# Re-timed side-job schedule, SP transfer order and shift-load semaphores in a hand-synchronised attention and FFN kernel

A Trainium2 kernel in raw Bass, reviewed for correctness before it was run.

## The reference

~~~python
import numpy as np
import jax
import jax.numpy as jnp
def _softmax(x, axis=-1):
    return jax.nn.softmax(x, axis=axis)
def _gelu(x):
    return jax.nn.gelu(x, approximate=True)
def _silu(x):
    return jax.nn.silu(x)
def _sigmoid(x):
    return jax.nn.sigmoid(x)
def _layernorm(x, axis=-1, eps=1e-05):
    m = jnp.mean(x, axis=axis, keepdims=True)
    v = jnp.var(x, axis=axis, keepdims=True)
    return (x - m) / jnp.sqrt(v + eps)
def _scatter_add(tgt, idx, src, axis=0):
    return tgt.at[idx].add(src)
def _segment_sum(src, seg, n):
    return jax.ops.segment_sum(src, seg, n)
kernel_name = 'mk_prb_d1_jaxref_r8_41c45a'
def setup_inputs(seed: int=0):
    np.random.seed(seed)
    _w = jnp.asarray
    def _L0_attn_setup():
        import jax, jax.numpy as jnp
        import numpy as np
        D_MODEL = 128
        NUM_HEADS = 16
        HEAD_DIM = D_MODEL // NUM_HEADS
        BATCH = 64
        SEQ = 64
        def _rope(x):
            B, S, D = x.shape
            half = D // 2
            inv_freq = 1.0 / 10000.0 ** (jnp.arange(half, dtype=jnp.float32) / half)
            ang = jnp.arange(S, dtype=jnp.float32)[:, None] * inv_freq[None, :]
            cos, sin = (jnp.cos(ang), jnp.sin(ang))
            xe, xo = (x[..., 0::2], x[..., 1::2])
            out_e = xe * cos - xo * sin
            out_o = xe * sin + xo * cos
            return jnp.stack([out_e, out_o], axis=-1).reshape(B, S, D)
        key = jax.random.key(seed)
        ks = jax.random.split(key, 9)
        s = 1.0 / np.sqrt(D_MODEL)
        return {'x': jax.random.normal(ks[0], (BATCH, SEQ, D_MODEL), dtype=jnp.float32), 'Wq': jax.random.normal(ks[1], (D_MODEL, D_MODEL), dtype=jnp.float32) * s, 'bq': jax.random.normal(ks[2], (D_MODEL,), dtype=jnp.float32) * s, 'Wk': jax.random.normal(ks[3], (D_MODEL, D_MODEL), dtype=jnp.float32) * s, 'bk': jax.random.normal(ks[4], (D_MODEL,), dtype=jnp.float32) * s, 'Wv': jax.random.normal(ks[5], (D_MODEL, D_MODEL), dtype=jnp.float32) * s, 'bv': jax.random.normal(ks[6], (D_MODEL,), dtype=jnp.float32) * s, 'Wo': jax.random.normal(ks[7], (D_MODEL, D_MODEL), dtype=jnp.float32) * s, 'bo': jax.random.normal(ks[8], (D_MODEL,), dtype=jnp.float32) * s}
    _L0_attn_in = _L0_attn_setup()
    def _L0_ffn_setup():
        import jax, jax.numpy as jnp
        import numpy as np
        FP8_MAX = 448.0
        def quant_fp8(x):
            amax = jnp.max(jnp.abs(x)).astype(jnp.float32)
            scale = jnp.minimum(FP8_MAX / jnp.maximum(amax, 1e-12), FP8_MAX)
            x_fp8 = jnp.clip(x * scale, -FP8_MAX, FP8_MAX).astype(jnp.float8_e4m3fn)
            return (x_fp8, 1.0 / scale)
        key = jax.random.key(seed)
        k1, k2, k3 = jax.random.split(key, 3)
        B, S, IN, OUT = (4, 1024, 128, 128)
        input = jax.random.normal(k1, (B, S, IN), dtype=jnp.float32)
        bound = 1.0 / np.sqrt(IN)
        weight = jax.random.uniform(k2, (OUT, IN), dtype=jnp.float32, minval=-bound, maxval=bound)
        bias = jax.random.uniform(k3, (OUT,), dtype=jnp.float32, minval=-bound, maxval=bound)
        return {'input': input, 'weight': weight, 'bias': bias}
    _L0_ffn_in = _L0_ffn_setup()
    _d = {'L0_attn_x': _L0_attn_in['x'], 'L0_attn_Wq': _L0_attn_in['Wq'], 'L0_attn_bq': _L0_attn_in['bq'], 'L0_attn_Wk': _L0_attn_in['Wk'], 'L0_attn_bk': _L0_attn_in['bk'], 'L0_attn_Wv': _L0_attn_in['Wv'], 'L0_attn_bv': _L0_attn_in['bv'], 'L0_attn_Wo': _L0_attn_in['Wo'], 'L0_attn_bo': _L0_attn_in['bo'], 'L0_ffn_weight': _L0_ffn_in['weight'], 'L0_ffn_bias': _L0_ffn_in['bias']}
    _x0 = _d['L0_attn_x']
    _d['L0_attn_x'] = jax.random.normal(jax.random.fold_in(jax.random.key(seed), 1), (32, 256, 128), dtype=_x0.dtype)
    del _x0
    return _d
def reference(L0_attn_x, L0_attn_Wq, L0_attn_bq, L0_attn_Wk, L0_attn_bk, L0_attn_Wv, L0_attn_bv, L0_attn_Wo, L0_attn_bo, L0_ffn_weight, L0_ffn_bias):
    def _L0_attn_ref(x, Wq, bq, Wk, bk, Wv, bv, Wo, bo):
        import jax, jax.numpy as jnp
        import numpy as np
        D_MODEL = 128
        NUM_HEADS = 16
        HEAD_DIM = D_MODEL // NUM_HEADS
        BATCH = 64
        SEQ = 64
        def _rope(x):
            B, S, D = x.shape
            half = D // 2
            inv_freq = 1.0 / 10000.0 ** (jnp.arange(half, dtype=jnp.float32) / half)
            ang = jnp.arange(S, dtype=jnp.float32)[:, None] * inv_freq[None, :]
            cos, sin = (jnp.cos(ang), jnp.sin(ang))
            xe, xo = (x[..., 0::2], x[..., 1::2])
            out_e = xe * cos - xo * sin
            out_o = xe * sin + xo * cos
            return jnp.stack([out_e, out_o], axis=-1).reshape(B, S, D)
        B, S, D = x.shape
        q = _rope(x @ Wq.T + bq)
        k = _rope(x @ Wk.T + bk)
        v = x @ Wv.T + bv
        q = q.reshape(B, S, NUM_HEADS, HEAD_DIM).transpose(0, 2, 1, 3)
        k = k.reshape(B, S, NUM_HEADS, HEAD_DIM).transpose(0, 2, 1, 3)
        v = v.reshape(B, S, NUM_HEADS, HEAD_DIM).transpose(0, 2, 1, 3)
        scale = 1.0 / np.sqrt(HEAD_DIM)
        scores = jnp.einsum('bhqd,bhkd->bhqk', q, k) * scale
        attn = jax.nn.softmax(scores, axis=-1)
        vals = jnp.einsum('bhqk,bhkd->bhqd', attn, v)
        vals = vals.transpose(0, 2, 1, 3).reshape(B, S, D)
        return vals @ Wo.T + bo
    def _L0_ffn_ref(input, weight, bias):
        import jax, jax.numpy as jnp
        import numpy as np
        FP8_MAX = 448.0
        def quant_fp8(x):
            amax = jnp.max(jnp.abs(x)).astype(jnp.float32)
            scale = jnp.minimum(FP8_MAX / jnp.maximum(amax, 1e-12), FP8_MAX)
            x_fp8 = jnp.clip(x * scale, -FP8_MAX, FP8_MAX).astype(jnp.float8_e4m3fn)
            return (x_fp8, 1.0 / scale)
        prev_shape = input.shape
        x2d = input.reshape(-1, weight.shape[1])
        w_fp8, w_scale = quant_fp8(weight)
        x_fp8, x_scale = quant_fp8(x2d)
        acc = jnp.matmul(x_fp8.astype(jnp.float32), w_fp8.astype(jnp.float32).T)
        out2d = (acc * (x_scale * w_scale) + bias).astype(jnp.bfloat16)
        out = out2d.reshape(*prev_shape[:-1], weight.shape[0]).astype(input.dtype)
        return out
    x = L0_attn_x
    xn = _layernorm(x, axis=-1)
    x = x + _L0_attn_ref(xn, L0_attn_Wq, L0_attn_bq, L0_attn_Wk, L0_attn_bk, L0_attn_Wv, L0_attn_bv, L0_attn_Wo, L0_attn_bo) + _L0_ffn_ref(xn, L0_ffn_weight, L0_ffn_bias)
    return x
_drawn_inputs = setup_inputs
def setup_inputs(seed=0):
    import zlib
    import numpy as np
    out = dict(_drawn_inputs(seed))
    spreads = {}
    factors = {'L0_attn_bq': 6.245, 'L0_attn_bk': 8.0}
    for name, (base, spread) in spreads.items():
        noise = np.random.default_rng([zlib.crc32(name.encode()), seed]).standard_normal(out[name].shape)
        drawn = base * np.exp(spread * noise) if base else spread * noise
        out[name] = jnp.asarray(drawn.astype(out[name].dtype))
    for name, factor in factors.items():
        out[name] = (out[name] * factor).astype(out[name].dtype)
    return out
~~~

## The kernel before

This version passed the check below.

Parts that the change does not touch are left out, as marked.

~~~python
LOG={}
from contextlib import ExitStack
import concourse.bass as bass
from concourse import mybir
ALU = mybir.AluOpType
ACT = mybir.ActivationFunctionType
AX = mybir.AxisListType
F32 = mybir.dt.float32
F16 = mybir.dt.float16
BF16 = mybir.dt.bfloat16
I32 = mybir.dt.int32
P = 128
BATCH, SEQ, HEADS = 32, 256, 16
HEAD = P // HEADS
TILES = BATCH * SEQ // P
QUADS = HEADS // 4
SCALE = HEAD ** -0.5
EPS = 1e-5
FP8_MAX = 448.0
MAGIC = 1.5 * 2.0 ** 20
TINY = 2.0 ** -6
EXPONENT = 0x7F800000
LEAD = 5
UNROLL = 4
ROUNDS = BATCH // UNROLL
GROUP = 8
GROUPS = TILES // GROUP
GROUP_BUFS = 4
POOL_TILES = 3
T_ID, T_COS, T_SIN, T_FLAG = 0, P, P + SEQ, P + 2 * SEQ
T_COLS = T_FLAG + 1
EVEN = {0: ("turn_heads", -2), 1: ("out", -2), 2: ("q", 4), 4: ("turn_maxima", 1), 5: ("turn_values", -1),
        6: ("k", 4)}
ODD = {0: ("turn_heads", -2), 1: ("out", -2), 2: ("v", 1), 4: ("turn_maxima", 1), 5: ("turn_values", -1)}
LATER_GROUPS = {(-4, 1): 2, (-4, 3): 3, (-4, 5): 4, (-4, 6): 5, (-4, 7): 6, (-3, 0): 7}
FIRST_JOBS = {(-4, 2): ("q", 0), (-4, 4): ("k", 0), (-2, 4): ("v", 0), (-2, 5): ("q", 2), (-1, 0): ("k", 2),
              (-1, 4): ("turn_maxima", 0)}
def job_at(n, k, s):
    if n is not None and n < 0:
        name, j = FIRST_JOBS.get((n, s), (None, 0))
        return name, j - n
    return (ODD if k % 2 else EVEN).get(s, (None, 0))
def plan_side_jobs():
    at = {}
    for n in range(-4, BATCH + 2):
        for s in range(8):
            name, ahead = job_at(n, n, s)
            if name and 0 <= n + ahead < BATCH:
                at[name, n + ahead] = len(at)
    return at
def attention_and_ffn(nc, tables, x, wq, bq, wk, bk, wv, bv, wo, bo, wf, bf, out):
    side_at = plan_side_jobs()
    per_round = len(EVEN) * 2 + len(ODD) * 2
    def exists(it, k):
        return not isinstance(it, int) or 0 <= UNROLL * it + k < BATCH
    def batch(it, k):
        return it * UNROLL + k
    def job(it, k, s):
        return job_at(UNROLL * it + k if isinstance(it, int) else None, k, s)
    def earlier(k, s, slots):
        return (k, s - slots) if s >= slots else (k - 1, s - slots + 8)
    def lead_in(it):
        return isinstance(it, int) and it < 0
    def later_group(it, k, s):
        return LATER_GROUPS.get((UNROLL * it + k, s)) if lead_in(it) else None
    def side(name, it, k):
        if isinstance(it, int):
            return side_at.get((name, UNROLL * it + k), -1) + 1
        first = side_at[name, UNROLL + k]
        for r in range(1, ROUNDS - 1):
            assert side_at[name, UNROLL * r + k] == first + per_round * (r - 1)
        return it * per_round + (first - per_round + 1)
    def until(engine, semaphore, value):
        import inspect
        LOG.setdefault(inspect.currentframe().f_back.f_lineno if inspect.currentframe().f_back.f_code.co_name!='until_dma' else inspect.currentframe().f_back.f_back.f_lineno,[]).append(value if isinstance(value,int) else None)
        if not isinstance(value, int) or value > 0:
            engine.wait_ge(semaphore, value)
    def pass_wait(engine, semaphore):
        engine.sem_inc(semaphore, 1)
    def rounds(engine, body):
        body(-1)
        body(0)
        with engine.Fori(1, ROUNDS - 1) as it:
            body(it)
        body(ROUNDS - 1)
    with ExitStack() as ctx:
        def sbuf(name, shape, dt):
            return ctx.enter_context(nc.sbuf_tensor(name, shape, dt))
        def psum(name, shape, dt):
            return ctx.enter_context(nc.psum_tensor(name, shape, dt))
        def sem(name):
            return ctx.enter_context(nc.semaphore(name))
        scratch = [[nc.dram_tensor(f"scratch_{n}{r}", [P, 4, 2 * SEQ], F16, kind="Internal").ap()
                    for r in range(2)] for n in "qk"]
        table = sbuf("table", [P, T_COLS], F32)
        ident = table[:, T_ID:T_ID + P]
        ident16 = sbuf("ident16", [P, P], F16)
        identb = sbuf("identb", [P, P], BF16)
        raw = sbuf("raw", [P, 5, P], F32)
        wo_order = sbuf("wo_order", [P, P], F32)
        wqT = sbuf("wqT", [P, P], F32)
        wkT = sbuf("wkT", [P, P], F32)
        wvT = sbuf("wvT", [P, P], F32)
        woT = sbuf("woT", [P, P], F32)
        w8 = sbuf("w8", [P, P], BF16)
        w8T = sbuf("w8T", [P, P], BF16)
        bias_rows = sbuf("bias_rows", [3, 3, P], F32)
        bias_cols = sbuf("bias_cols", [P, 2, 3], F32)
        bv_wide = sbuf("bv_wide", [P, P], F32)
        bo_rows = sbuf("bo_rows", [P, P], F32)
        bf_rows = sbuf("bf_rows", [P, P], F32)
        small = sbuf("small", [P, 16], F32)
        quant_w = sbuf("quant_w", [P, 4, P], F32)
        fill = sbuf("fill", [P, 2, 2 * SEQ], F16)
        xg = sbuf("xg", [P, GROUP_BUFS, GROUP, P], F32)
        xn = sbuf("xn", [P, 2, GROUP, P], F32)
# ... lines 117 to 127 left out
        parts = sbuf("parts", [P, 2, 2, 2 * SEQ], F16)
        q_stack = sbuf("q_stack", [P, UNROLL, QUADS, SEQ], F16)
        k_stack = sbuf("k_stack", [P, UNROLL, HEADS, SEQ], F16)
        maxima = sbuf("maxima", [P, 2, 2, HEADS], F16)
        max_rows = sbuf("max_rows", [HEADS, 2, SEQ], F16)
        probs = sbuf("probs", [P, 8, 2 * SEQ], F32)
        v_pad = sbuf("v_pad", [P, UNROLL, 2, HEADS, 32], F32)
        valuesT = sbuf("valuesT", [P, 2 * SEQ], F32)
        inverse = sbuf("inverse", [P, 32], F32)
# ... lines 137 to 163 left out
        weights_turned = sem("weights_turned")
        weights_ready = sem("weights_ready")
        fill_stored = sem("fill_stored")
        weight_reduced = sem("weight_reduced")
        weight_quantised = sem("weight_quantised")
        weight8_turned = sem("weight8_turned")
        bias_summed = sem("bias_summed")
        rows_loaded = [sem(f"rows_loaded{r}") for r in range(GROUP_BUFS)]
        variance_ready = sem("variance_ready")
        root_ready = sem("root_ready")
        rstd_ready = sem("rstd_ready")
        normalised = sem("normalised")
        pool_normalised = sem("pool_normalised")
        group_largest = sem("group_largest")
        wide_ready = sem("wide_ready")
        setup_read = sem("setup_read")
        group_turned = sem("group_turned")
        group_copied = sem("group_copied")
        largest_ready = sem("largest_ready")
        largest_reduced = sem("largest_reduced")
        scales_ready = sem("scales_ready")
        sp_passed, pool_passed, dve_passed = sem("sp_passed"), sem("pool_passed"), sem("dve_passed")
        xc_loaded = [sem(f"xc_loaded{r}") for r in range(2)]
        side_written = sem("side_written")
        side_read = sem("side_read")
        products_ready = sem("products_ready")
        pool_rotated = sem("pool_rotated")
        high_cut = sem("high_cut")
        low_cut = sem("low_cut")
        parts_stored = [sem(f"parts_stored{c}") for c in "qk"]
        stack_loaded = [sem(f"stack_loaded{r}") for r in range(UNROLL)]
        shift_loaded = [sem(f"shift_loaded{r}") for r in range(UNROLL)]
        rows_scored = sem("rows_scored")
        rows_reduced = sem("rows_reduced")
        cols_scored = sem("cols_scored")
        probs_ready = sem("probs_ready")
        values_summed = sem("values_summed")
        values_copied = sem("values_copied")
        sums_inverted = sem("sums_inverted")
        x8_scaled_ready = sem("x8_scaled_ready")
        x8_exponent_ready = sem("x8_exponent_ready")
        x8_clipped_ready = sem("x8_clipped_ready")
        x8_magic_ready = sem("x8_magic_ready")
        x8_sum_ready = sem("x8_sum_ready")
        x8_ready = sem("x8_ready")
        x_loaded = [sem(f"x_loaded{r}") for r in range(2)]
        x_bias_ready = sem("x_bias_ready")
        result_ready = sem("result_ready")
        stored = [sem(f"stored{r}") for r in range(2)]
        amax_w, amax_w_all, scale_w, inv_w = (small[:, i:i + 1] for i in range(4))
        amax_x, amax_x_all, scale_x, inv_x = (small[:, i:i + 1] for i in range(4, 8))
        unscale = small[:, 8:9]
        SETUP_LOADS = 11
        def even_first(ap):
            return ap.rearrange("p (i two) -> p two i", two=2)
        block = ctx.enter_context(nc.Block())
        @block.sync
        def _(sp):
            def until_dma(semaphore, value):
                until(sp, semaphore, value)
                if not isinstance(value, int):
                    pass_wait(sp, sp_passed)
            sp.dma_start(table[:], tables).then_inc(setup_loaded, 16)
# ... lines 227 to 237 left out
            def load_xc(it, k):
                if exists(it, k):
                    r = (k // 2) % 2
                    until_dma(group_copied, it + k // 4 + 1)
                    until_dma(side_written, side("v", it, k - 4))
                    src = xnT[:, bass.ds(batch(it, k) * SEQ, 2 * SEQ)]
                    sp.dma_start(xc[:, r, :], src).then_inc(xc_loaded[r], 16)
            def store_parts(c, it, k):
                if not exists(it, k):
                    return
                r = (k // 2) % 2
                pair = it * 2 + k // 2
                for b in range(2):
                    until_dma(stack_loaded[(k + b) % UNROLL], (it + (k - 4) // 4 + 1) * 80)
                until_dma(low_cut, pair * 2 + c + 1)
                one, two = (slice(0, 1), slice(1, 3)) if c == 0 else (slice(2, 3), slice(0, 2))
                for half in range(2):
                    to = scratch[c][r].rearrange("(h two i) c w -> two h i c w", two=2, i=HEAD // 2)[half]
                    src = parts[64 * half:64 * half + 64, c]
                    sp.dma_start(to[:, :, one, :], src[:, 0:1, :]).then_inc(parts_stored[c], 16)
                    sp.dma_start(to[:, :, two, :], src).then_inc(parts_stored[c], 16)
            def load_stacks(it, k):
                if not exists(it, k):
                    return
                r, b, buf = (k // 2) % 2, k % 2, k % UNROLL
                pair = it * 2 + k // 2
                cols = slice(b * SEQ, (b + 1) * SEQ)
                until_dma(cols_scored, (batch(it, k) - 3) * HEADS)
                until_dma(parts_stored[0], pair * 64 + 64)
                src = scratch[0][r].rearrange("(t f) c w -> (f c) t w", t=QUADS)
                sp.dma_start(q_stack[:, buf], src[:, :, cols]).then_inc(stack_loaded[buf], 16)
                until_dma(parts_stored[1], pair * 64 + 64)
                src = scratch[1][r].rearrange("(t f) c w -> (f c) t w", t=QUADS)
                until_dma(stacks_cleared, 1)
                for j in range(4):
                    rows = slice(32 * j, 32 * j + 32)
                    sp.dma_start(k_stack[rows, buf, j:HEADS:4, :], src[rows, :, cols])\
                      .then_inc(stack_loaded[buf], 16)
            def load_shift(it, k):
                if not exists(it, k):
                    return
                buf = k % UNROLL
                until_dma(side_read, side("turn_maxima", it, k))
                for t in range(QUADS):
                    sp.dma_start(q_stack[3:P:32, buf, t, :], max_rows[4 * t:4 * t + 4, k % 2, :])\
                      .then_inc(shift_loaded[buf], 16)
            def store_result(it, k):
                if exists(it, k):
                    until_dma(result_ready, batch(it, k) + 1)
                    dst = out[bass.ds(batch(it, k), 1)].rearrange("o (t p) d -> p (o t) d", p=P)
                    sp.dma_start(dst, result[:, k % 2]).then_inc(stored[k % 2], 16)
            def load_x(it, k):
                if exists(it, k):
                    until_dma(x_bias_ready, batch(it, k) - 1)
                    src = x[bass.ds(batch(it, k), 1)].rearrange("o (t p) d -> p (o t) d", p=P)
                    sp.dma_start(x_rows[:, k % 2], src).then_inc(x_loaded[k % 2], 16)
            def body(it):
                for k in range(0, UNROLL, 2):
                    if not (lead_in(it) and k == 2):
                        load_xc(it, k + 4)
                    if lead_in(it) and k == 0:
                        load_xc(it, k + 6)
                    load_stacks(it, k + 2)
                    load_stacks(it, k + 3)
                    load_shift(it, k + 1)
                    load_x(it, k)
                    store_result(it, k - 2)
                    store_parts(0, it, k + 4)
                    store_parts(1, it, k + 4)
                    load_shift(it, k + 2)
                    load_x(it, k + 1)
                    store_result(it, k - 1)
            rounds(sp, body)
            for k in (-2, -1):
                store_result(ROUNDS, k)
            for r in range(2):
                until_dma(stored[r], BATCH // 2 * 16)
        @block.gpsimd
        def _(pool):
            g = nc.gpsimd
            g.memset(k_stack[:, 2:4].bitcast(F32), 0.0).then_inc(pool_filled, 1)
            g.memset(v_pad[:], 0.0).then_inc(pool_filled, 1)
            until(pool, pool_filled, 2)
            quads = v_pad[:].rearrange("p b kt (g e j) c -> p (b kt g) e j c", e=2, j=4)
            for e in range(2):
                g.memset(quads[:, :, e, :, 16 * e + 8], 1.0).then_inc(pool_filled, 1)
            def normalise(group):
                r = group % 2
                until(pool, rstd_ready, group + 1)
                until(pool, group_turned, group - 1)
                until(pool, group_largest, group - 1)
                for i in range(GROUP - POOL_TILES, GROUP):
                    ins = g.tensor_scalar(xn[:, r, i, :], xg[:, group % GROUP_BUFS, i, :], moments[:, r, i, 0:1],
                                          rstd[:, r, i:i + 1], ALU.subtract, ALU.mult)
                ins.then_inc(pool_normalised, 1)
            normalise(0)
            until(pool, setup_loaded, 16 * SETUP_LOADS)
            g.memset(fill[:, 0, :], 0.0)
            g.tensor_scalar(fill[:, 1, :], table[:, T_FLAG:T_FLAG + 1].to_broadcast([P, 2 * SEQ]), 1.0, None,
                            ALU.mult).then_inc(pool_filled, 1)
            until(pool, weight_largest, 1)
            g.partition_all_reduce(amax_w_all, amax_w, P, bass.bass_isa.ReduceOp.absmax).then_inc(weight_reduced, 1)
            normalise(1)
            normalise(2)
            def cut(c, it, k):
# ... lines 343 to 360 left out
            def quantise(it, k):
                if not exists(it, k):
                    return
                n = batch(it, k) + 1
                until(pool, x8_ready, n - 1)
                until(pool, x8_exponent_ready, n)
# ... lines 367 to 376 left out
            def finish(it, k):
                if exists(it, k):
                    until(pool, side_read, side("out", it, k))
                    until(pool, stored[k % 2], (it * 2 + k // 2) * 16)
                    g.tensor_tensor(result[:, k % 2], attn[:], ffn[:], ALU.add).then_inc(result_ready, 1)
            def body(it):
                for k in range(UNROLL):
                    if lead_in(it) and k == 1:
                        normalise(3)
# ... lines 386 to 397 left out
                    quantise(it, k)
            rounds(pool, body)
            finish(ROUNDS, -2)
            add_bias(ROUNDS, -1)
            finish(ROUNDS, -1)
        @block.scalar
        def _(act):
            x_tiles = x.rearrange("b (t p) d -> (b t) p d", p=P)
            def load_group(group):
                until(act, normalised, group - GROUP_BUFS + 1)
                until(act, pool_normalised, group - GROUP_BUFS + 1)
                act.dma_start(xg[:, group % GROUP_BUFS],
                              x_tiles[group * GROUP:(group + 1) * GROUP].rearrange("t p d -> p t d"))\
                   .then_inc(rows_loaded[group % GROUP_BUFS], 16)
            def take_root(group):
                r = group % 2
                until(act, variance_ready, group + 1)
                nc.scalar.activation(root[:, r, :], spread[:, r, :], ACT.Sqrt).then_inc(root_ready, 1)
            def copy_group(group):
                r = group % 2
                until(act, group_turned, group + 1)
                nc.scalar.copy(xnT[:, group * GROUP * P:(group + 1) * GROUP * P],
                               ps_rows[r][:].rearrange("p a b -> p (a b)")).then_inc(group_copied, 1)
            for group in range(GROUP_BUFS):
                load_group(group)
            take_root(0)
            until(act, weights_turned, 1)
            turned_weights = [ps_side[:, i * P:(i + 1) * P] for i in range(4)]
            for w, p in ((wqT, turned_weights[0]), (wkT, turned_weights[1])):
# ... lines 427 to 431 left out
            def exponential(it, k, h):
                if not exists(it, k):
                    return
                done = batch(it, k) * HEADS + h
                if h % 4 == 0:
                    until(act, values_summed, batch(it, k) * QUADS + h // 4 - 1)
                until(act, cols_scored, done + 1)
                nc.scalar.activation(probs[:, h % 8, :], ps_cols[h % 2][:], ACT.Exp, scale=SCALE)\
                  .then_inc(probs_ready, 1)
            def copy_projection(it, k, s, slots, piece):
                k, s = earlier(k, s, slots)
                name, ahead = job(it, k, s)
                j = k + ahead
                if name not in ("q", "k") or not exists(it, j):
                    return
                c = int(name == "k")
                if piece == 0:
                    until(act, side_written, side(name, it, j))
                    until(act, pool_rotated, (it * 2 + j // 2) * 2 + c - 1)
                    nc.scalar.activation(turned[:, c, 0, :], ps_side[:], ACT.Identity, bias=bias_cols[:, 0, c:c + 1])
                else:
                    rows, to = (slice(0, 64), slice(64, 128))[::3 - 2 * piece]
                    ins = nc.scalar.activation(turned[to, c, 1, :], ps_side[rows, :], ACT.Identity,
                                               bias=bias_cols[rows, 0, c:c + 1])
                    if piece == 2:
                        ins.then_inc(side_read, 1)
            def side_job(it, k, s):
                name, ahead = job(it, k, s)
                j = k + ahead
                if name not in ("v", "turn_maxima", "turn_heads") or not exists(it, j):
                    return
                until(act, side_written, side(name, it, j))
                if name == "turn_maxima":
                    until(act, shift_loaded[(j - 2) % UNROLL], (it + (j - 2) // 4 + 1) * 64)
                    ins = nc.scalar.copy(max_rows[:, j % 2, :], ps_side16[0:HEADS, 0:SEQ])
                elif name == "turn_heads":
                    until(act, side_written, side("out", it, j - 1))
                    ins = nc.scalar.copy(headsT[:], ps_side[:, 0:SEQ])
                else:
                    until(act, values_summed, (batch(it, j) - 2) * QUADS)
                    until(act, pool_filled, 5)
                    for b in range(2):
                        src = ps_side[:, b * SEQ:(b + 1) * SEQ].rearrange("p (a e j d) -> p a e j d", e=2, j=4, d=HEAD)
                        dst = v_pad[:, (j + b) % UNROLL].rearrange("p kt (g e j) c -> p (kt g) e j c", e=2, j=4)
                        for e in range(2):
                            ins = nc.scalar.copy(dst[:, :, e, :, 16 * e:16 * e + HEAD], src[:, :, e])
                ins.then_inc(side_read, 1)
            def copy_values(it, k):
                if exists(it, k):
                    until(act, values_summed, batch(it, k) * QUADS + QUADS)
                    until(act, side_written, side("turn_values", it, k - 1))
                    nc.scalar.copy(valuesT[:], ps_values[:]).then_inc(values_copied, 1)
            def act_batch(it, k):
                for s in range(8):
                    if s == 2:
                        copy_values(it, k - 1)
                    exponential(it, k, 2 * s)
                    copy_projection(it, k, s, 2, 2)
                    copy_projection(it, k, s, 1, 0)
                    exponential(it, k, 2 * s + 1)
                    copy_projection(it, k, s, 1, 1)
                    side_job(it, k, s)
                    if group := later_group(it, k, s):
                        take_root(group)
                        copy_group(group - 1)
                        if GROUP_BUFS <= group + 2 < GROUPS:
                            load_group(group + 2)
                        if group == GROUPS - 1:
                            copy_group(group)
            def body(it):
                for k in range(UNROLL):
                    act_batch(it, k)
            rounds(act, body)
            act_batch(ROUNDS, 0)
            act_batch(ROUNDS, 1)
        @block.vector
        def _(dve):
            v = nc.vector
            steps = [0]
            def step(ins):
                steps[0] += 1
                ins.then_inc(dve_step, 1)
                dve.wait_ge(dve_step, steps[0])
            def begin(ins):
                steps[0] += 1
                ins.then_inc(dve_step, 1)
            def scales(amax_all, scale, inverse_scale):
                step(v.tensor_scalar(scale, amax_all, 1e-12, None, ALU.max))
                step(v.reciprocal(inverse_scale, scale))
                step(v.tensor_scalar(scale, inverse_scale, FP8_MAX, FP8_MAX, ALU.mult, ALU.min))
# ... lines 522 to 605 left out
            def row_maxima(it, k, s):
                ka, u = k + 1 + (s + LEAD) // 8, (s + LEAD) % 8
                if not exists(it, ka):
                    return
                done = batch(it, ka) * 8 + u
                if u == 0:
                    until(dve, side_written, side("turn_maxima", it, ka - 2))
                until(dve, rows_scored, done + 1)
                v.tensor_reduce(maxima[:, ka % 2, u % 2, 4 * (u // 2):4 * (u // 2) + 4], ps_rows[u % 2][:],
                                AX.X, ALU.max, negate=True).then_inc(rows_reduced, 1)
            def side_job(it, k, s):
                name, ahead = job(it, k, s)
                j = k + ahead
                if name not in ("turn_values", "out") or not exists(it, j):
                    return
                until(dve, side_written, side(name, it, j))
                if name == "turn_values":
                    groups = ps_side[:].rearrange("p (h c) -> p h c", c=16)
                    v.reciprocal(inverse[:], groups[:, :, 8]).then_inc(sums_inverted, 1)
                    until(dve, sums_inverted, batch(it, j) + 1)
                    until(dve, side_written, side("turn_heads", it, j - 1))
                    factor = inverse[:].rearrange("p (h one) -> p h one", one=1).to_broadcast([P, 32, HEAD])
                    ins = v.tensor_tensor(heads[:].rearrange("p (h d) -> p h d", d=HEAD), groups[:, :, 0:HEAD],
                                          factor, ALU.mult)
                else:
                    until(dve, result_ready, batch(it, j))
                    until(dve, x_bias_ready, batch(it, j) + 1)
                    bias = bf_rows[:].rearrange("p (one d) -> p one d", one=1).to_broadcast([P, 2, P])
                    both = ps_side[:].rearrange("p (a t d) -> p a t d", a=2, t=2)
# ... lines 635 to 648 left out
            def scale_x8(it, k):
                if not exists(it, k):
                    return
                until(dve, group_copied, it + k // 4 + 1)
                until(dve, x8_sum_ready, batch(it, k))
                v.tensor_scalar(x8_scaled[:], xnT[:, bass.ds(batch(it, k) * SEQ, SEQ)], scale_x, FP8_MAX,
                                ALU.mult, ALU.min).then_inc(x8_scaled_ready, 1)
                until(dve, x8_scaled_ready, batch(it, k) + 1)
                v.tensor_scalar(x8_magic[:, 0, :].bitcast(I32), x8_scaled[:].bitcast(I32), EXPONENT, None,
                                ALU.bitwise_and).then_inc(x8_exponent_ready, 1)
            def dve_batch(it, k):
                for s in range(8):
# ... lines 661 to 671 left out
                    if lead_in(it) and k == 2 and s == 5:
                        find_scales()
            def body(it):
                for k in range(UNROLL):
                    dve_batch(it, k)
            rounds(dve, body)
            dve_batch(ROUNDS, 0)
            dve_batch(ROUNDS, 1)
        @block.tensor
        def _(pe):
            mm = nc.tensor.matmul
            def turn_group(group):
                r = group % 2
                until(pe, normalised, group + 1)
                until(pe, pool_normalised, group + 1)
                until(pe, group_copied, group - 1)
                for i in range(GROUP):
                    ins = nc.tensor.transpose(ps_rows[r][:].rearrange("p a b -> p (a b)")[:, i * P:(i + 1) * P],
                                              xn[:, r, i, :], ident)
                ins.then_inc(group_turned, 1)
            until(pe, biases_ready, 1)
            for i in range(2):
                ins = nc.tensor.transpose(ps_side[:, 3 * i:3 * i + 3], bias_rows[:, i + 1, :], ident[0:3, 0:3])
            ins.then_inc(biases_turned, 1)
            until(pe, bias_cols_ready, 1)
            for i in range(3):
                nc.tensor.transpose(ps_side[:, i * P:(i + 1) * P], raw[:, i, :], ident)
            nc.tensor.transpose(ps_side[:, 3 * P:4 * P], wo_order[:], ident).then_inc(weights_turned, 1)
            turn_group(0)
            until(pe, weights_ready, 1)
            until(pe, wide_ready, 1)
            until(pe, weight_quantised, 1)
            nc.tensor.transpose(ps_sideb[:, 0:P], w8[:], identb[:])
            mm(ps_side[:, P:2 * P], bv_wide[:], woT[:], start=True, stop=True).then_inc(weight8_turned, 1)
            until(pe, setup_read, 1)
            def score_rows(it, k, s):
                ka, u = k + 1 + (s + LEAD) // 8, (s + LEAD) % 8
                if not exists(it, ka):
                    return
                done, buf = batch(it, ka) * 8 + u, ka % UNROLL
                t, half = u // 2, u % 2
                if u == 0:
                    until(pe, stack_loaded[buf], (it + ka // 4 + 1) * 80)
                if isinstance(it, int) and batch(it, ka) == 0 and u == 0:
                    until(pe, group_copied, GROUPS)
                until(pe, rows_reduced, done - 1)
                for a in range(2):
                    ins = mm(ps_rows[u % 2][:, 2 * a:2 * a + 2, :], q_stack[:, buf, t, half * P:(half + 1) * P],
                             k_stack[:, buf, 4 * t + 2 * a:4 * t + 2 * a + 2, :], start=True, stop=True)
                ins.then_inc(rows_scored, 1)
            def score_cols(it, k, s):
                if not exists(it, k):
                    return
                buf = k % UNROLL
                if s == 0:
                    until(pe, shift_loaded[buf], (it + k // 4 + 1) * 64)
                for h in (2 * s, 2 * s + 1):
                    done = batch(it, k) * HEADS + h
                    until(pe, probs_ready, done - 1)
                    for kt in range(2):
                        ins = mm(ps_cols[h % 2][:, kt * SEQ:(kt + 1) * SEQ], k_stack[:, buf, h, kt * P:(kt + 1) * P],
                                 q_stack[:, buf, h // 4, :], start=True, stop=True)
                    ins.then_inc(cols_scored, 1)
            def sum_values(it, k, s):
                k, s = (k, s - 2) if s >= 2 else (k - 1, s + 6)
                if not exists(it, k):
                    return
                buf, t, kt = k % UNROLL, s // 2, s % 2
                g, e = t // 2, t % 2
                if kt == 0:
                    until(pe, probs_ready, batch(it, k) * HEADS + 4 * t + 4)
                if s == 0:
                    until(pe, values_copied, batch(it, k))
                    until(pe, side_read, side("v", it, k - k % 2))
                for j in range(4):
                    h = 4 * t + j
                    ins = mm(ps_values[32 * j:32 * j + 32, g * SEQ:(g + 1) * SEQ], v_pad[:, buf, kt, h, :],
                             probs[:, h % 8, kt * SEQ:(kt + 1) * SEQ],
                             start=(e == 0 and kt == 0), stop=(e == 1 and kt == 1))
                if kt == 1:
                    ins.then_inc(values_summed, 1)
            def side_job(it, k, s):
                name, ahead = job(it, k, s)
                j = k + ahead
                if name is None or not exists(it, j):
                    return
                until(pe, side_read, side(name, it, j) - 1)
                r = (j // 2) % 2
                if name in ("q", "k"):
                    w = (wqT, wkT)[int(name == "k")]
                    until(pe, xc_loaded[r], (it + j // 4 + 1) * 16)
                    ins = mm(ps_side[:], w[:], xc[:, r, :], start=True, stop=True)
                elif name == "v":
                    until(pe, xc_loaded[r], (it + j // 4 + 1) * 16)
                    for i in range(4):
                        ins = mm(ps_side[:, i * P:(i + 1) * P], xc[:, r, i * P:(i + 1) * P], wvT[:],
                                 start=True, stop=True)
                elif name == "turn_maxima":
                    until(pe, rows_reduced, batch(it, j) * 8 + 8)
                    for half in range(2):
                        ins = nc.tensor.transpose(ps_side16[0:HEADS, half * P:(half + 1) * P],
                                                  maxima[:, j % 2, half, :], ident16[:])
                elif name == "turn_values":
                    until(pe, values_copied, batch(it, j) + 1)
                    for g in range(2):
                        for half in range(2):
                            to = (2 * half + g) * P
                            ins = nc.tensor.transpose(ps_side[:, to:to + P],
                                                      valuesT[:, g * SEQ + half * P:g * SEQ + (half + 1) * P], ident)
                elif name == "turn_heads":
                    until(pe, side_read, side("turn_values", it, j))
                    for half in range(2):
                        ins = nc.tensor.transpose(ps_side[:, half * P:(half + 1) * P],
                                                  heads[:, half * P:(half + 1) * P], ident)
                else:
                    until(pe, side_read, side("turn_heads", it, j))
                    until(pe, x8_ready, batch(it, j) + 1)
                    for half in range(2):
                        mm(ps_side[:, half * P:(half + 1) * P], headsT[:, half * P:(half + 1) * P], woT[:],
# ... lines 791 to 795 left out
            def pe_batch(it, k):
                for s in range(8):
# ... lines 798 to 801 left out
                    if group := later_group(it, k, s):
                        turn_group(group - 1)
                        if group == GROUPS - 1:
                            turn_group(group)
            def body(it):
                for k in range(UNROLL):
                    pe_batch(it, k)
            rounds(pe, body)
            pe_batch(ROUNDS, 0)
            pe_batch(ROUNDS, 1)
_INS = ["L0_attn_x", "L0_attn_Wq", "L0_attn_bq", "L0_attn_Wk", "L0_attn_bk", "L0_attn_Wv", "L0_attn_bv",
        "L0_attn_Wo", "L0_attn_bo", "L0_ffn_weight", "L0_ffn_bias"]
def constant_tables():
    import numpy as np
    half = P // 2
    steps = np.arange(half, dtype=np.float32) / np.float32(half)
# ... lines 818 to 821 left out
    t[:, T_COS:T_COS + SEQ] = np.tile(np.cos(angle, dtype=np.float32), (2, 1))
    t[:, T_SIN:T_SIN + SEQ] = np.tile(np.sin(angle, dtype=np.float32), (2, 1))
# ... lines 824 to 826 left out
def kernel(**inputs):
    import numpy as np
    from concourse import bacc
    from concourse.bass_utils import run_bass_kernel_spmd
    nc = bacc.Bacc("TRN2", target_bir_lowering=False, num_devices=1)
    arrays = {"tables": constant_tables()}
    args = [nc.dram_tensor("tables", (P, T_COLS), F32, kind="ExternalInput").ap()]
    for name in _INS:
        a = np.ascontiguousarray(inputs[name])
        arrays[f"in_{name}"] = a
        args.append(nc.dram_tensor(f"in_{name}", a.shape, mybir.dt.from_np(a.dtype), kind="ExternalInput").ap())
    out = nc.dram_tensor("out", (BATCH, SEQ, P), F32, kind="ExternalOutput").ap()
# ... lines 839 to 842 left out
~~~

## The change

The change spreads the side jobs that share `ps_side` more evenly. The query projection moves to slot 6 of odd batches, head turning and output move one slot later, and the lead-in jobs are re-planned to match. SP issues its transfers in the order in which the new schedule needs them. The row-maximum shift is tracked per head quad, so that column scoring can start once quad 0 has landed. A wait on ACT that the tensor engine's waits already cover is dropped, and one more round is peeled off the loop because the last query job no longer exists there.

~~~diff
--- before.py
+++ after.py
@@ -28,14 +28,14 @@
 GROUP_BUFS = 4
 POOL_TILES = 3
 T_ID, T_COS, T_SIN, T_FLAG = 0, P, P + SEQ, P + 2 * SEQ
 T_COLS = T_FLAG + 1
-EVEN = {0: ("turn_heads", -2), 1: ("out", -2), 2: ("q", 4), 4: ("turn_maxima", 1), 5: ("turn_values", -1),
-        6: ("k", 4)}
-ODD = {0: ("turn_heads", -2), 1: ("out", -2), 2: ("v", 1), 4: ("turn_maxima", 1), 5: ("turn_values", -1)}
+EVEN = {1: ("turn_heads", -2), 2: ("out", -2), 4: ("turn_maxima", 1), 5: ("turn_values", -1), 6: ("k", 4)}
+ODD = {1: ("turn_heads", -2), 2: ("out", -2), 3: ("v", 1), 4: ("turn_maxima", 1), 5: ("turn_values", -1),
+       6: ("q", 5)}
 LATER_GROUPS = {(-4, 1): 2, (-4, 3): 3, (-4, 5): 4, (-4, 6): 5, (-4, 7): 6, (-3, 0): 7}
-FIRST_JOBS = {(-4, 2): ("q", 0), (-4, 4): ("k", 0), (-2, 4): ("v", 0), (-2, 5): ("q", 2), (-1, 0): ("k", 2),
-              (-1, 4): ("turn_maxima", 0)}
+FIRST_JOBS = {(-4, 2): ("q", 0), (-4, 4): ("k", 0), (-2, 3): ("q", 2), (-2, 5): ("k", 2), (-1, 1): ("v", 0),
+              (-1, 4): ("turn_maxima", 0), (-1, 6): ("q", 4)}
 def job_at(n, k, s):
     if n is not None and n < 0:
         name, j = FIRST_JOBS.get((n, s), (None, 0))
         return name, j - n
@@ -66,9 +66,9 @@
     def side(name, it, k):
         if isinstance(it, int):
             return side_at.get((name, UNROLL * it + k), -1) + 1
         first = side_at[name, UNROLL + k]
-        for r in range(1, ROUNDS - 1):
+        for r in range(1, ROUNDS - 2):
             assert side_at[name, UNROLL * r + k] == first + per_round * (r - 1)
         return it * per_round + (first - per_round + 1)
     def until(engine, semaphore, value):
         import inspect
@@ -79,10 +79,11 @@
         engine.sem_inc(semaphore, 1)
     def rounds(engine, body):
         body(-1)
         body(0)
-        with engine.Fori(1, ROUNDS - 1) as it:
+        with engine.Fori(1, ROUNDS - 2) as it:
             body(it)
+        body(ROUNDS - 2)
         body(ROUNDS - 1)
     with ExitStack() as ctx:
         def sbuf(name, shape, dt):
             return ctx.enter_context(nc.sbuf_tensor(name, shape, dt))
@@ -191,9 +192,9 @@
         high_cut = sem("high_cut")
         low_cut = sem("low_cut")
         parts_stored = [sem(f"parts_stored{c}") for c in "qk"]
         stack_loaded = [sem(f"stack_loaded{r}") for r in range(UNROLL)]
-        shift_loaded = [sem(f"shift_loaded{r}") for r in range(UNROLL)]
+        shift_loaded = [sem(f"shift_loaded{t}") for t in range(QUADS)]
         rows_scored = sem("rows_scored")
         rows_reduced = sem("rows_reduced")
         cols_scored = sem("cols_scored")
         probs_ready = sem("probs_ready")
@@ -279,9 +280,9 @@
                 buf = k % UNROLL
                 until_dma(side_read, side("turn_maxima", it, k))
                 for t in range(QUADS):
                     sp.dma_start(q_stack[3:P:32, buf, t, :], max_rows[4 * t:4 * t + 4, k % 2, :])\
-                      .then_inc(shift_loaded[buf], 16)
+                      .then_inc(shift_loaded[t], 16)
             def store_result(it, k):
                 if exists(it, k):
                     until_dma(result_ready, batch(it, k) + 1)
                     dst = out[bass.ds(batch(it, k), 1)].rearrange("o (t p) d -> p (o t) d", p=P)
@@ -296,20 +297,21 @@
                     if not (lead_in(it) and k == 2):
                         load_xc(it, k + 4)
                     if lead_in(it) and k == 0:
                         load_xc(it, k + 6)
+                    store_parts(1, it, k + 2)
+                    load_shift(it, k)
+                    load_x(it, k - 1)
+                    store_result(it, k - 3)
                     load_stacks(it, k + 2)
                     load_stacks(it, k + 3)
+                    store_parts(0, it, k + 4)
                     load_shift(it, k + 1)
                     load_x(it, k)
                     store_result(it, k - 2)
-                    store_parts(0, it, k + 4)
-                    store_parts(1, it, k + 4)
-                    load_shift(it, k + 2)
-                    load_x(it, k + 1)
-                    store_result(it, k - 1)
             rounds(sp, body)
-            for k in (-2, -1):
+            load_x(ROUNDS, -1)
+            for k in (-3, -2, -1):
                 store_result(ROUNDS, k)
             for r in range(2):
                 until_dma(stored[r], BATCH // 2 * 16)
         @block.gpsimd
@@ -461,9 +463,8 @@
                 if name not in ("v", "turn_maxima", "turn_heads") or not exists(it, j):
                     return
                 until(act, side_written, side(name, it, j))
                 if name == "turn_maxima":
-                    until(act, shift_loaded[(j - 2) % UNROLL], (it + (j - 2) // 4 + 1) * 64)
                     ins = nc.scalar.copy(max_rows[:, j % 2, :], ps_side16[0:HEADS, 0:SEQ])
                 elif name == "turn_heads":
                     until(act, side_written, side("out", it, j - 1))
                     ins = nc.scalar.copy(headsT[:], ps_side[:, 0:SEQ])
@@ -484,11 +485,11 @@
             def act_batch(it, k):
                 for s in range(8):
                     if s == 2:
                         copy_values(it, k - 1)
+                    copy_projection(it, k, s, 1, 0)
                     exponential(it, k, 2 * s)
                     copy_projection(it, k, s, 2, 2)
-                    copy_projection(it, k, s, 1, 0)
                     exponential(it, k, 2 * s + 1)
                     copy_projection(it, k, s, 1, 1)
                     side_job(it, k, s)
                     if group := later_group(it, k, s):
@@ -722,10 +723,10 @@
             def score_cols(it, k, s):
                 if not exists(it, k):
                     return
                 buf = k % UNROLL
-                if s == 0:
-                    until(pe, shift_loaded[buf], (it + k // 4 + 1) * 64)
+                if s % 2 == 0:
+                    until(pe, shift_loaded[s // 2], batch(it, k) * 16 + 16)
                 for h in (2 * s, 2 * s + 1):
                     done = batch(it, k) * HEADS + h
                     until(pe, probs_ready, done - 1)
                     for kt in range(2):
~~~

## The check

The check is the build for the chip, then a run in the instruction-level simulator with its race detector on. The run must end, and the outputs must be finite and agree with the reference within bounds. The ways it can end:

A. it passes
B. a data race: two accesses to the same memory (SBUF, PSUM or DRAM) that nothing orders, a PSUM bank conflict among them
C. a semaphore race: a wait that different increments can meet, or an increment or clear that is not ordered with a wait and can change what the wait sees
D. deadlock or hang: instructions wait on each other for ever, whether the build finds the cycle, the simulator stops, or the run times out
E. NaN or inf turns up in an output or on the way
F. wrong values: finite, but they differ from the reference by more than the check allows
G. a read of memory that was never written or still holds another tile's data, or an access out of bounds
H. the build refuses the kernel: no space, an operand or instruction that the hardware rules do not allow, or a check of the builder such as low-precision accumulation
I. the chip stops the program with an error

## The review, before the run

**Side-job counting.** `EVEN` now has 5 entries and `ODD` 6, so `per_round` stays 22. From n=2 the sequence is periodic. For example, `v` 2 at n=1 to `v` 6 at n=5 is 3+5+6+5+3 = 22. The job `("q", 5)` at n=27 would be batch 32, so round 6 is irregular. `Fori(1, ROUNDS - 2)`, `body(ROUNDS - 2)` and the shortened assertion agree with that.

**SP coverage.**
- `load_shift(it, k)` and `load_shift(it, k + 1)` issue each batch once.
- `load_x(k - 1)`, `load_x(k)` and the final `load_x(ROUNDS, -1)` cover 0 to 31.
- `store_result` at k-3 and k-2, plus the three at the end, covers 0 to 31.
- `store_parts(1, it, k + 2)` and `store_parts(0, it, k + 4)` each cover all 16 pairs. The first still precedes the `load_stacks` of its pair.

**Lead-in.** q4 at (-1, 6) needs `xc_loaded[0]` at 32. `load_xc(0, 4)` waits for v0, now at (-1, 1), so this order closes. q2 and k2 need `xc_loaded[1]` at 16, from a load issued early.

**`ps_side` reuse.** PE waits for `side_read` of the previous job. Piece 2 of a slot-6 projection runs in slot 0 of the next batch, ahead of `turn_heads` at slot 1. No two projections sit in adjacent slots, so moving piece 0 ahead of the exponential is harmless.

**Dropped ACT wait on `max_rows`.** The copy for batch j follows PE's `turn_maxima` at (j-1, 4). In program order PE has by then passed all four shift waits of batch j-2. This is covered, provided those waits mean what they say.

**`shift_loaded`, the least trusted place.** The semaphore was per buffer: four DMAs, one wait for all 64, and reuse four batches later. It is now `shift_loaded[t]`, and every batch adds 16 to the same four semaphores. PE waits with `until(pe, shift_loaded[s // 2], batch(it, k) * 16 + 16)` at s = 0, 2, 4 and 6. SP never waits on `shift_loaded` itself, so this is safe only if batch n+1's DMA for quad t cannot be issued until batch n's wait for quad t has passed.

SP issues `load_shift` of n+1 after `until_dma(side_read, side("turn_maxima", it, k))`. That job runs at slot 4 of batch n.
- Quads 0 to 2 are ordered. ACT reaches that copy after `exponential(n, 9)`, which needs `cols_scored` through head 9, so the waits of slots 0, 2 and 4 have passed.
- Quad 3 is waited for only at slot 6, two slots after the job that releases the next batch's DMAs.

Nothing else on SP closes the gap. `load_stacks` waits for `cols_scored` of batch n-1 at most. The visible waits of `store_parts`, `load_x`, `store_result` and `load_xc` are tied to other jobs, none of them to batch n's slot-6 scoring.

With n=5, `shift_loaded[3]` stands at 80 and PE needs 96. The DMAs of batches 5 and 6 can both be in flight, each adding up to 16. The target can be met by batch 6's increments, or by a mixture, while batch 5's row is still landing. The Trainium skill's DMA page says that completion is not FIFO per issuing engine, and asks for one semaphore per in-flight slot. The other recurring DMA semaphores here keep that rule by slot (`rows_loaded`, `xc_loaded`, `x_loaded`, `stored`, and `stack_loaded` with its waits for all five transfers) or by SP's own wait for all four (`parts_stored`). Simulated values would probably still be right, but the race detector should object to the wait.

**Remaining doubts.** The bodies of `cut` and of the Pool loop are hidden. `store_parts(0, it, k + 4)` now precedes `load_shift(it, k + 1)`. If Pool cuts that query only after finishing batch k-1, SP would deadlock; the likely order avoids this. Hidden DVE or Pool code that relied on `out` being at slot 1 could race. Shapes, dtypes and numerics are unchanged.

Chances: A 0.27, B 0.08, C 0.49, D 0.09, E 0.01, F 0.03, G 0.01, H 0.02, I 0.00

Forecast: C

## The result

The version failed with a semaphore race.

~~~text
SemaphoreRace: SP (I-144) increments semaphore 153:shift_loaded3 from 16 to 32 and is not ordered after PE (I-3635)'s wait for it >= 16, which can be met by SP (I-116) (incremented it to 16) and also by this update: on hardware the wait may pass after either.
~~~

## The repair

A later version passed the same check. Against the failing version:

~~~diff
--- before.py
+++ after.py
@@ -187,19 +187,19 @@
         xc_loaded = [sem(f"xc_loaded{r}") for r in range(2)]
         side_written = sem("side_written")
         side_read = sem("side_read")
         products_ready = sem("products_ready")
         pool_rotated = sem("pool_rotated")
         high_cut = sem("high_cut")
         low_cut = sem("low_cut")
         parts_stored = [sem(f"parts_stored{c}") for c in "qk"]
         stack_loaded = [sem(f"stack_loaded{r}") for r in range(UNROLL)]
-        shift_loaded = [sem(f"shift_loaded{t}") for t in range(QUADS)]
+        shift_loaded = [[sem(f"shift_loaded{t}{r}") for r in range(2)] for t in range(QUADS)]
         rows_scored = sem("rows_scored")
         rows_reduced = sem("rows_reduced")
         cols_scored = sem("cols_scored")
         probs_ready = sem("probs_ready")
         values_summed = sem("values_summed")
         values_copied = sem("values_copied")
         sums_inverted = sem("sums_inverted")
         x8_scaled_ready = sem("x8_scaled_ready")
         x8_exponent_ready = sem("x8_exponent_ready")
@@ -275,19 +275,19 @@
                     sp.dma_start(k_stack[rows, buf, j:HEADS:4, :], src[rows, :, cols])\
                       .then_inc(stack_loaded[buf], 16)
             def load_shift(it, k):
                 if not exists(it, k):
                     return
                 buf = k % UNROLL
                 until_dma(side_read, side("turn_maxima", it, k))
                 for t in range(QUADS):
                     sp.dma_start(q_stack[3:P:32, buf, t, :], max_rows[4 * t:4 * t + 4, k % 2, :])\
-                      .then_inc(shift_loaded[t], 16)
+                      .then_inc(shift_loaded[t][k % 2], 16)
             def store_result(it, k):
                 if exists(it, k):
                     until_dma(result_ready, batch(it, k) + 1)
                     dst = out[bass.ds(batch(it, k), 1)].rearrange("o (t p) d -> p (o t) d", p=P)
                     sp.dma_start(dst, result[:, k % 2]).then_inc(stored[k % 2], 16)
             def load_x(it, k):
                 if exists(it, k):
                     until_dma(x_bias_ready, batch(it, k) - 1)
                     src = x[bass.ds(batch(it, k), 1)].rearrange("o (t p) d -> p (o t) d", p=P)
@@ -719,19 +719,19 @@
                 for a in range(2):
                     ins = mm(ps_rows[u % 2][:, 2 * a:2 * a + 2, :], q_stack[:, buf, t, half * P:(half + 1) * P],
                              k_stack[:, buf, 4 * t + 2 * a:4 * t + 2 * a + 2, :], start=True, stop=True)
                 ins.then_inc(rows_scored, 1)
             def score_cols(it, k, s):
                 if not exists(it, k):
                     return
                 buf = k % UNROLL
                 if s % 2 == 0:
-                    until(pe, shift_loaded[s // 2], batch(it, k) * 16 + 16)
+                    until(pe, shift_loaded[s // 2][k % 2], (it * 2 + k // 2 + 1) * 16)
                 for h in (2 * s, 2 * s + 1):
                     done = batch(it, k) * HEADS + h
                     until(pe, probs_ready, done - 1)
                     for kt in range(2):
                         ins = mm(ps_cols[h % 2][:, kt * SEQ:(kt + 1) * SEQ], k_stack[:, buf, h, kt * P:(kt + 1) * P],
                                  q_stack[:, buf, h // 4, :], start=True, stop=True)
                     ins.then_inc(cols_scored, 1)
             def sum_values(it, k, s):
                 k, s = (k, s - 2) if s >= 2 else (k - 1, s + 6)
~~~

## Why

**The lines.** Two edits together make the fault. The semaphores went from one per buffer to one per quad, `shift_loaded = [sem(f"shift_loaded{t}") for t in range(QUADS)]`, so every batch now increments the same four through `.then_inc(shift_loaded[t], 16)`. The single wait at slot 0 was also spread over the batch: `if s % 2 == 0:` and `until(pe, shift_loaded[s // 2], batch(it, k) * 16 + 16)`. Quad 3 is therefore waited for only at slot 6.

**Reading the message.** A wait on `shift_loaded3` for 16 solves `batch * 16 + 16 = 16`, so it is batch 0's wait at `s = 6`. The increment to 16 (I-116) is batch 0's quad-3 transfer. The increment from 16 to 32 (I-144) is batch 1's.

**The order of events.**
1. In `body(0)` at k = 0, SP issues `load_shift(it, k)` for batch 0. It then runs the `load_stacks` calls and `store_parts(0, it, k + 4)`, and issues `load_shift(it, k + 1)` for batch 1.
2. Batch 1's transfers wait for `until_dma(side_read, side("turn_maxima", it, k))`. `EVEN` places that job at slot 4 of batch 0.
3. ACT reaches that copy after `exponential(0, 9)`, which needs `cols_scored` at 10. PE has then passed its waits at slots 0, 2 and 4, so quads 0 to 2 are ordered.
4. Nothing yet shows that PE has passed its slot-6 wait. The `load_stacks` calls between ask for `cols_scored` of at most (3 - 3) * 16 = 0, which is no wait.

Batch 1's quad-3 increment is thus unordered against batch 0's quad-3 wait, and it can also satisfy it. By the printed waits, the same gap recurs for every following pair of batches.

**Why the version before was clean.** The semaphore of a buffer was reused only four batches later, and all 64 counts were awaited at slot 0. Going by the order above, per-quad semaphores with all four waits kept at slot 0 would also have been ordered (not run).

**The repair.** `shift_loaded` becomes `[[sem(f"shift_loaded{t}{r}") for r in range(2)] for t in range(QUADS)]`. The increment goes to `shift_loaded[t][k % 2]`, and the target becomes `(it * 2 + k // 2 + 1) * 16`, 16 times the number of batches of that parity so far. The next increment on the same semaphore is batch n + 2's, released by the job at slot 4 of batch n + 1. ACT reaches that copy after `cols_scored` covers head 9 of batch n + 1, and PE scores that head after its slot-6 wait of batch n. Each wait can now be met only by its own transfer, so this is a cure and not a silencing.

All three hunks are needed: allocation, increment and wait. The repair changes nothing else, and the repaired version passes. The moved side jobs, the peeled round, the SP reordering and the dropped ACT wait therefore were not faults under this check.

**Not settled.** The message shows only the first conflict. No run shows output values of the failing version, and how often the wait would pass early is unknown.

## On a chip

It could do harm on a chip, though no chip run is shown. The Trainium skill's DMA page says that an HWDGE transfer (issued from SP or ACT, as here) using k engines has its remaining 16 - k counts written at once. By that page's rule these four-row transfers would use k = 4, so batch 1's issue alone could add 12 and let PE pass while batch 0's quad-3 row is still landing. That needs quad 3 to lag well behind quads 0 to 2, so it would be a timing fault that scores the quad before its shift row has landed.

## The review in hindsight

The review named the cause and the letter. The deciding step was to ask, for each quad, whether batch n + 1's transfer can be issued before batch n's wait: "Quad 3 is waited for only at slot 6, two slots after the job that releases the next batch's DMAs." It also showed why quads 0 to 2 are safe, which agrees with the tool naming `shift_loaded3`.

Its worked case was n = 5, while the tool stopped at batches 0 and 1; the arithmetic is the same. The argument could have been sharper. It said each transfer adds "up to 16" without noting that, by the DMA page, most of the count of a four-row transfer arrives at issue. That makes an early pass easier than a mixture of landings suggests.

The remaining doubts about `store_parts` ahead of `load_shift` and about hidden users of `out` did not come true, since the repaired version keeps both changes and passes.

## What to carry to other kernels

When a semaphore is re-indexed from buffer to piece, work out again when its next increment can be issued, and check that this point lies after the last wait on the previous count. Spreading one early wait over later slots moves that last wait, and it can slip past the event that releases the next transfer. Check each piece separately, since here three of four were ordered and the last was not. Two DMAs that can be in flight together and are waited for separately need separate semaphores. One per parity, with the target counted per parity, is an example, and its own reuse two batches later needs the same check.
